# A change to a kernel

A Trainium2 kernel in Tile for eight cores. Each change is traced through the code before it is run; then its result is given, and at the end why.

## The inputs

From the reference program:

~~~python
kernel_name = 'mk_hybrid_d1_jaxref_r8_e5d653'
~~~

The reference program's inputs, by name, type and shape, before any split over the cores:

~~~text
L0_attn_a_x: bfloat16 [4, 1024, 128]
L0_attn_a_qkv_w: bfloat16 [384, 128]
L0_attn_a_qkv_b: bfloat16 [384]
L0_attn_a_out_w: bfloat16 [128, 128]
L0_attn_a_out_b: bfloat16 [128]
L0_attn_b_Wq_down: bfloat16 [128, 1024]
L0_attn_b_Wk_down: bfloat16 [128, 1024]
L0_attn_b_Wv_down: bfloat16 [128, 1024]
L0_attn_b_Wq_up_c: bfloat16 [64, 4]
L0_attn_b_Wq_up_e: bfloat16 [64, 4]
L0_attn_b_Wk_up_c: bfloat16 [64, 4]
L0_attn_b_Wk_up_e: bfloat16 [64, 4]
L0_attn_b_Wv_up: bfloat16 [64, 8]
L0_attn_b_Wc: bfloat16 [128, 128]
L0_ffn_W_exp: bfloat16 [128, 512]
L0_ffn_b_exp: bfloat16 [512]
L0_ffn_up_weights: bfloat16 [9, 256, 2, 2]
L0_ffn_up_bias: bfloat16 [512]
L0_ffn_down_weights: bfloat16 [9, 256, 2, 2]
L0_ffn_W_con: bfloat16 [512, 128]
L0_ffn_b_con: bfloat16 [128]
L0_ffn_down_bias: bfloat16 [128]
~~~

## The kernel

This version passes the check below. Parts that the changes do not touch are left out, as marked.

~~~python
import math
import ml_dtypes
import numpy as np
from concourse import bass, mybir
from concourse.libnrt import (
    TRN2_NUM_CORES_PER_NODE,
    PhysicalAddress,
    get_dma_mask_from_physical,
    logical_to_physical_core_id,
)
from concourse.kernels.custom_comms.operand import DstId, remote_transfer
F32 = mybir.dt.float32
BF = mybir.dt.bfloat16
ALU = mybir.AluOpType
ACTF = mybir.ActivationFunctionType
NODE = TRN2_NUM_CORES_PER_NODE
BF_NP = ml_dtypes.bfloat16
NBS = (3, 2)
CHUNKS = [[0, 1], [2], [3]]
OFFSET = 60.0
ALL8 = ("core_a", "core_b", "hbm")
def input_shard_spec():
    return {
        "L0_attn_b_Wq_down": (None, ALL8),
        "L0_attn_b_Wk_down": (None, ALL8),
        "L0_attn_b_Wv_down": (None, ALL8),
        "L0_ffn_W_exp": (ALL8, None),
        "L0_ffn_W_con": (None, ALL8),
    }
def _bf(a):
    return np.ascontiguousarray(np.asarray(a, dtype=np.float32).astype(BF_NP))
def _consts():
    c = {}
    ident = np.eye(128)
    sel = np.zeros((128, 4, 4, 32))
    sels = np.zeros((128, 4, 4, 32))
    for h in range(16):
        for d in range(8):
            sel[h * 8 + d, h // 4, h % 4, d] = 1
            sels[h * 8 + d, h // 4, h % 4, 8] = 1
    c["sel"] = _bf(np.concatenate([ident, sels.reshape(128, 512), sel.reshape(128, 512)], 1))
    tab = np.zeros((2, 128, 1536))
    dtab = np.zeros((2, 128, 17, 64))
    trig = np.zeros((2, 8, 2, 1024), dtype=np.float32)
    inv = (1.0 / np.float32(10000.0) ** (np.arange(0, 4, 2, dtype=np.float32) / np.float32(4))).astype(np.float32)
    fr = (np.arange(1024, dtype=np.float32)[:, None] * inv[None, :]).astype(np.float32)
    emb = np.concatenate([fr, fr], -1)
    cos, sin = np.cos(emb), np.sin(emb)
    for cc in range(2):
# ... lines 50 to 54 left out
        for j in range(4):
# ... lines 56 to 63 left out
            tab[cc, b + 20, 512:] = -OFFSET
        trig[cc, :4, 0, :] = 1
        trig[cc, 4:, 0, :] = cos[allt].T
        trig[cc, 4:, 1, :] = sin[allt].T
        kj = np.concatenate([64 * cc + np.arange(64), 64 * (1 - cc) + np.arange(64)])
        qi = 64 * cc + np.arange(64)
# ... lines 70 to 73 left out
    c["tab"] = _bf(tab.reshape(256, 1536))
    c["trig"] = np.ascontiguousarray(trig.reshape(16, 2048))
    c["dtab"] = _bf(dtab.reshape(256, 17 * 64))
    cols = np.zeros((128, 8), dtype=np.float32)
# ... lines 78 to 101 left out
def _phys(logical, node):
    return logical_to_physical_core_id(logical, node, trn_type="TRN2")
# ... lines 104 to 121 left out
def kernel(tc, ins, outs):
    nc = tc.nc
    C = _consts()
    dram = {k: nc.inline_tensor(v, name="c_" + k) for k, v in C.items()}
    G8 = [list(range(8))]
    v, sc, pe, gp = nc.vector, nc.scalar, nc.tensor, nc.gpsimd
    from collections import deque
    from contextlib import ExitStack
    es = ExitStack()
    with es:
        cp = es.enter_context(tc.sbuf_pool(name="const", bufs=1))
        wk = es.enter_context(tc.sbuf_pool(name="work", bufs=2))
# ... lines 134 to 137 left out
        def ct(name, shape, dt=BF):
            return cp.tile(shape, dt, name=name)
        def misc(dt=F32):
            return psM.tile([128, 512 if dt == F32 else 1024], dt, name="misc", tag="misc")
        def big(i):
            return psS[i].tile([128, NBS[i], 512], F32, name="S%d" % i, tag="S")
# ... lines 144 to 146 left out
        X = ct("X", [128, 2, 4, 128])
# ... lines 148 to 151 left out
        sc.dma_start(out=sel[:, 0:640], in_=dram["sel"][:, 0:640])
        for s_, eng, pid in ((0, nc.sync, pid_s), (1, sc, pid_a)):
# ... lines 154 to 162 left out
        sc.dma_start(out=brow[:], in_=ins["L0_attn_a_qkv_b"][:].unsqueeze(0))
        cols = ct("cols", [128, 8], F32)
        sc.dma_start(out=cols[:], in_=dram["cols"][:, :])
# ... lines 166 to 202 left out
        trig = ct("trig", [128, 2, 1024], F32)
# ... lines 204 to 213 left out
        WE = ct("WE", [128, 2, 16, 32])
# ... lines 215 to 227 left out
        def ln_stats(src, n, tag):
            st = wk.tile([128, n, 6], F32, name="st" + tag)
            mv = wk.tile([128, n, 2], F32, name="mv" + tag)
            ve = wk.tile([128, n], F32, name="ve" + tag)
            rs = wk.tile([128, n], F32, name="rs" + tag)
            for i in range(n):
                v.bn_stats(st[:, i, :], src[i])
            for i in range(n):
                v.bn_aggr(mv[:, i, :], st[:, i, :])
            v.tensor_scalar(ve[:], mv[:, :, 1], 1e-5, None, ALU.add)
            gp.tensor_tensor(rs[:], ve[:], nhalf[:, 0:n], op=ALU.pow)
            return mv, rs
        def gen_layernorm(src, n, dst, tag):
            mv, rs = ln_stats([src[:, i, :] for i in range(n)], n, tag)
            yield
            for i in range(n):
                v.tensor_scalar(dst[:, i, :], src[:, i, :], mv[:, i, 0:1], rs[:, i : i + 1], ALU.subtract, ALU.mult)
        def to_feature_major(src, n, dst):
            ps = misc(BF)
            for i in range(n):
                pe.transpose(ps[:, i * 128 : (i + 1) * 128], src[:, i, :], ident)
            v.tensor_copy(dst, ps[:, 0 : n * 128])
# ... lines 250 to 260 left out
        ps = misc(BF)
# ... lines 262 to 269 left out
        Z = ct("Z", [128, 2, 4, 2, 64])
        qc = ct("qc", [128, 512])
        prod = ct("prod", [128, 512])
        def norm_half(hf, mv, rs):
            norm_half_b(hf, norm_half_a(hf, mv, rs))
        def norm_half_a(hf, mv, rs):
            xn = wk.tile([128, 2, 2, 128], BF, name="xn")
            nm = wk.tile([128, 2], F32, name="nm")
            v.scalar_tensor_tensor(nm[:], mv[:, 2:4, 0], -1.0, rs[:, 2:4], op0=ALU.mult, op1=ALU.mult)
            for i in range(2):
                v.tensor_scalar(xn[:, 0, i], X[:, 0, 2 * hf + i], mv[:, i, 0:1], rs[:, i : i + 1], ALU.subtract, ALU.mult)
                sc.activation(xn[:, 1, i], X[:, 1, 2 * hf + i], ACTF.Identity, bias=nm[:, i : i + 1], scale=rs[:, 2 + i : 3 + i])
            return xn
        def norm_half_b(hf, xn):
            ps = misc(BF)
            for i in range(4):
                pe.transpose(ps[:, i * 128 : (i + 1) * 128], xn[:, i // 2, i % 2], ident)
            v.tensor_copy(Z[:, hf].rearrange("p k s r -> p s k r"), ps[:, 0:512].rearrange("p (s k r) -> p s k r", s=2, r=64))
        def stats_half(hf):
            return ln_stats([X[:, s_, 2 * hf + i] for s_ in range(2) for i in range(2)], 4, "x")
        def products(hf):
            c0 = 256 * hf
            ps, ps2 = misc(), misc()
            pe.matmul(ps[:, 0:256], wT[:, 0, :], Z[:, hf, :, 0], start=True, stop=True)
            pe.matmul(ps2[:, 0:256], wT[:, 1, :], Z[:, hf, :, 0], start=True, stop=True)
            v.tensor_scalar(qc[:, c0 : c0 + 256], ps[:, 0:256], bcol[:, 4:5], None, ALU.add)
            v.tensor_tensor(prod[:, c0 : c0 + 256], ps2[:, 0:256], qc[:, c0 : c0 + 256], op=ALU.mult)
        def prep_q(g, hf):
            ps = misc()[:, 0:256]
            c0, c1 = 256 * hf, 256 * hf + 256
            pe.matmul(ps, WE[:, 0, 4 * g : 4 * g + 4, :].rearrange("p h e -> p (h e)"), Z[:, hf, :, 0], start=True, stop=False)
            pe.matmul(ps, selsg(g), prod[:, c0:c1], start=False, stop=True)
            v.scalar_tensor_tensor(qlo[g][:, c0:c1], ps, bcol[:, g : g + 1], tab[:, c0:c1], op0=ALU.add, op1=ALU.add)
            v.tensor_scalar(qno[g][:, c0:c1], qlo[g][:, c0:c1], cols[:, 1:2], None, ALU.mult)
            v.tensor_scalar(qup[g][:, c0:c1], qlo[g][:, c0:c1], cols[:, 0:1], None, ALU.mult)
        def prep_k(g, half, h0, h1):
# ... lines 306 to 313 left out
            v.scalar_tensor_tensor(
# ... lines 315 to 318 left out
                op0=ALU.mult,
                op1=ALU.add,
            )
        def value_mm(ps, o, wv, z):
            pe.matmul(ps[:, o : o + 128], z.rearrange("p s r -> p (s r)"), wv, start=True, stop=True, skip_group_check=True)
        def prep_v(hf):
            ps = misc()
            for kb in range(4):
                value_mm(ps, kb * 128, wT[:, 2, :], Z[:, hf, kb])
            v.tensor_copy(vA[:, 4 * hf : 4 * hf + 4, :, 0:8], ps[:].rearrange("p (k h d) -> p k h d", h=16, d=8))
        def gen_prep(g):
            for half in range(2):
                prep_k(g, half, 0, 2)
                yield
            prep_q(g, 0)
            yield
        def gen_prep2():
            products(1)
            yield
            for g in range(4):
                prep_q(g, 1)
                yield
# ... lines 341 to 343 left out
        bvr = ct("bvr", [1, 128])
        gp.tensor_copy(brc[:, 0:512].rearrange("o (h e) -> o h e", h=16)[:, :, 0:8], bsrc[:, 0])
        gp.tensor_copy(brc[:, 512:640].rearrange("o (h d) -> o h d", h=16), bsrc[:, 0])
        gp.tensor_copy(bvr[:].rearrange("o (h d) -> o h d", h=16), bsrc[:, 2])
        for fin in fins:
            gp.memset(fin[:], 1.0)
        gp.memset(vB[:, :, :, 8:9], 1.0)
        bcol = ct("bcol", [128, 6], F32)
        norm_half(0, *mv0)
        xn1 = norm_half_a(1, *mv1)
        ps = misc()
        for t in range(6):
            lt = brc[:, 128 * t : 128 * t + 128] if t < 5 else bvr[:]
            pe.matmul(ps[:, t : t + 1], lt, ones[:, 0:1], start=True, stop=True, skip_group_check=True)
        v.tensor_copy(bcol[:], ps[:, 0:6])
        products(0)
# ... lines 360 to 363 left out
        def gen_start():
            prep_v(0)
            yield
            prep_k(0, 0, 1, 2)
            prep_k(0, 1, 1, 2)
            yield
            prep_v(1)
            yield
        class Part:
            pass
        seq = []
        def make_parts(ci, causal):
            qts = CHUNKS[ci]
            total = sum(min(128, 128 * qt + 128 - 64 * kb) for qt in qts for kb in range(2 * qt + 2)) if causal else 4096
            limit = min(512, -(-total // (-(-total // 512)) // 64) * 64)
# ... lines 379 to 381 left out
            if causal:
                halves = [t for t in todo if t[2] - t[1] == 64]
                todo = [t for t in todo if t not in halves]
                todo.insert(0, halves[0])
                if len(halves) > 1:
                    todo.insert(1 + (limit - 64) // 128, halves[1])
            for kb, lo, hi in todo:
                if True:
                    if used + hi - lo > limit:
                        banks.append((cur, used))
                        cur, used = [], 0
                    assert hi - lo == 128 or not used
                    cur.append((kb, lo, hi, used))
                    used += hi - lo
            banks.append((cur, used))
            info = []
            for slots, w in banks:
                runs, diags = [], []
                for kb, lo, hi, o in slots:
                    for t in range(lo // 64, hi // 64):
                        src = 3 if causal else (1 if t < kb else 2 if t == kb else 0)
                        oo = o + 64 * t - lo
                        r = runs[-1] if runs else None
                        if r and r[0] == kb and r[1] == src and r[3] == 64 * t and r[4] + r[3] - r[2] == oo:
                            r[3] = 64 * t + 64
                        else:
                            runs.append([kb, src, 64 * t, 64 * t + 64, oo])
                        if t == kb:
                            diags.append(oo)
                info.append((slots, w, runs, diags))
            if causal:
                order = [(h, b) for b in range(len(banks)) for h in range(16)]
            else:
                order = [(4 * g + j, b) for g in range(4) for b in range(len(banks)) for j in range(4)]
            parts = []
            while order:
                n = 1
                nb = NBS[len(seq) % 2]
                n = min(nb, len(order))
                p = Part()
                p.ent = [(h, b, info[b]) for h, b in order[:n]]
                order = order[n:]
                p.ci, p.causal, p.q0 = ci, causal, qts[0]
                p.first = p.last = False
                p.need = []
                p.si = len(seq) % 2
                p.pi = len(seq) % 4
                seq.append(p)
                parts.append(p)
            parts[0].first = parts[-1].last = True
            return parts
        def emit_qk(p):
            p.S = big(p.si)
            nr = max(len(e[2][2]) for e in p.ent)
            for ri in range(nr):
                for bi, (h, b, (slots, w, runs, diags)) in enumerate(p.ent):
                    if ri >= len(runs):
                        continue
                    kb, src, lo, hi, o = runs[ri]
                    g, r0 = h // 4, 32 * (h % 4)
                    qop = (qlo, qup, qno, qB)[src][g]
                    kop = (kB if p.causal else kA)[g]
                    pe.matmul(
                        p.S[:, bi, o : o + hi - lo],
                        kop[r0 : r0 + 32, kb].rearrange("p a r -> p (a r)"),
                        qop[r0 : r0 + 32, lo:hi],
                        start=(ri == 0),
                        stop=(ri == len(runs) - 1),
                        skip_group_check=True,
                    )
        def emit_exp(p):
            n = len(p.ent)
            p.P = Ps[p.pi][:, :, 64:576]
            p.P0 = Ps[p.pi]
            i = 0
            while i < n:
                j = i + 1
                w = p.ent[i][2][1]
                while j < n and p.ent[j][2][1] == w:
                    j += 1
                sc.activation(p.P[:, i:j, 0:w], p.S[:, i:j, 0:w], ACTF.Exp)
                i = j
            i = 0
            while i < n:
                j = i + 1
                while j < n and p.ent[j][1] == p.ent[i][1] and p.ent[j][0] == p.ent[j - 1][0] + 1:
                    j += 1
                h0 = p.ent[i][0]
                for o in p.ent[i][2][3]:
                    pd = p.P[:, i:j, o : o + 64]
                    if p.causal:
                        v.tensor_tensor(pd, pd, dtab[:, 16:17, :].to_broadcast([128, j - i, 64]), op=ALU.min)
                    else:
                        v.tensor_tensor(pd, pd, dtab[:, h0 : h0 + j - i, :], op=ALU.mult)
                i = j
        def emit_pv(p, acc):
            vt = vB if p.causal else vA
            jobs = []
            for bi, (h, b, (slots, w, runs, diags)) in enumerate(p.ent):
                for kb, lo, hi, o in slots:
                    jobs.append((any(o <= d < o + hi - lo for d in diags), bi, h, kb, lo, hi, o))
            jobs.sort(key=lambda t: t[0])
            for ji, (_, bi, h, kb, lo, hi, o) in enumerate(jobs):
                qt = lo // 128
                base = ((qt - p.q0) * 16 + h) * 9
                pe.matmul(
                    acc[:, base : base + 9],
                    p.P0[:, bi, o + hi - lo - 64 : o + hi - lo + 64],
                    vt[:, kb, h, :],
                    start=(p.first and ji == 0),
                    stop=False,
                    skip_group_check=True,
                )
        def new_acc():
            acc = psA.tile([128, 512], F32, name="acc", tag="acc")
            return acc
        def normalise(n, acc):
            av = acc[:, 0 : n * 144].rearrange("p (t h e) -> p t h e", t=n, h=16)
            rec = wk.tile([128, n, 16], F32, name="rec")
            v.reciprocal(rec[:], av[:, :, :, 8])
            ao = wk.tile([128, n, 16, 8], BF, name="ao")
            for i in range(n):
                v.tensor_tensor(ao[:, i], av[:, i, :, 0:8], rec[:, i, :].unsqueeze(2).to_broadcast([128, 16, 8]), op=ALU.mult)
            for lim, op in ((1e30, ALU.is_le), (1e-30, ALU.is_ge)):
                v.scalar_tensor_tensor(good[:, 0:n], av[:, :, :, 8], lim, good[:, 0:n], op0=op, op1=ALU.mult)
            return ao
        def gen_project(n, ao, wo, base_x, out_x):
            aT = wk.tile([128, n * 128], BF, name="aT")
            to_feature_major(ao[:].rearrange("p t h d -> p t (h d)"), n, aT[:])
            yield
            ps = misc()
            for i in range(n):
                pe.matmul(ps[:, i * 128 : (i + 1) * 128], aT[:, i * 128 : (i + 1) * 128], wo, start=True, stop=True, skip_group_check=True)
            v.tensor_tensor(out_x, ps[:, 0 : n * 128].rearrange("p (t d) -> p t d", t=n), base_x, op=ALU.add)
        woT = ct("woT", [128, 128])
        xb = ct("xb", [128, 4, 128], F32)
        fb = ct("fb", [128, 128], F32)
        ab = ct("ab", [128, 128], F32)
        def gen_bias():
            ps = misc(BF)
            pe.transpose(ps[:, 0:128], outw[:], ident)
            v.tensor_copy(woT[:], ps[:, 0:128])
            bvb = ct("bvb", [128, 128])
            v.tensor_copy(bvb[:], bcol[:, 5:6].to_broadcast([128, 128]))
            yield
            ps = misc()
            pe.matmul(ps[:, 0:128], ones[:], rows[:, 1, :], start=True, stop=False, skip_group_check=True)
            pe.matmul(ps[:, 0:128], ones[:], rows[:, 2, :], start=False, stop=True, skip_group_check=True)
            v.tensor_copy(fb[:], ps[:, 0:128])
            yield
            ps = misc()
            pe.matmul(ps[:, 0:128], bvb[:], woT[:], start=True, stop=False, skip_group_check=True)
            pe.matmul(ps[:, 0:128], ones[:], rows[:, 0, :], start=False, stop=True, skip_group_check=True)
            v.tensor_copy(ab[:], ps[:, 0:128])
            gp.tensor_tensor(xb[:], X[:, 0], ab[:].unsqueeze(1).to_broadcast([128, 4, 128]), op=ALU.add)
            yield
        F = {}
        def gen_fold():
# ... lines 540 to 561 left out
            yu = wk.tile([128, 4, 17], F32, name="yu")
            v.tensor_copy(yu[:], ps[:, 0:128].rearrange("p (c f) -> p c f", c=4)[:, :, 0:17])
            yd = wk.tile([128, 4, 16], F32, name="yd")
            gp.tensor_copy(yd[:], wcon[:])
            yield
            dco = ct("dco", [128, 2, 9, 4, 2], F32)
            for u in range(2):
                for s in (7, 8):
                    pat = "p (a b) k -> p a b k" if s == 7 else "p (b a) k -> p a b k"
                    d = dco[:, u, s].rearrange(pat, a=2)
                    w = bw2[:, u, s - 7]
                    gp.tensor_copy(d[:, :, :, 0], w[:, :, 0:4:3])
                    for bit in range(2):
                        off = (1 + bit) if u == 0 else (2 - bit)
                        gp.tensor_copy(d[:, :, bit, 1], w[:, :, off])
            for u in range(2):
                ps = misc()
                for s in range(7):
# ... lines 580 to 583 left out
                    for k in range(2):
                        pe.matmul(out[:, :, k], bsel[:, s, 0, :], w0[k], start=True, stop=False, skip_group_check=True)
                        pe.matmul(out[:, :, k], bsel[:, s, 1, :], w1[k], start=False, stop=True, skip_group_check=True)
                v.tensor_copy(dco[:, u, 0:7].rearrange("p s c k -> p (s c k)"), ps[:, 0:56])
                yield
# ... lines 589 to 592 left out
            v.tensor_copy(mine[:, 0:80], ps[:, 0:80])
            v.tensor_scalar(mine[:, 32:64], ps[:, 32:64], 1.0 / math.sqrt(8.0), None, ALU.mult)
            yield
            ys, ws = [yu, yd], (17, 16)
            for step in range(9):
                t1s = []
                for u in range(2):
                    s = step if u == 0 else 8 - step
                    t1 = wk.tile([128, 4, ws[u]], F32, name="t1%d" % u)
                    gp.tensor_tensor(t1[:], ys[u][:], dco[:, u, s, :, 0].unsqueeze(2).to_broadcast([128, 4, ws[u]]), op=ALU.mult)
                    t1s.append(t1)
                yps = []
                for u in range(2):
                    s = step if u == 0 else 8 - step
                    if s < 7:
                        st = 2**s
                        yp = wk.tile([128, 4, ws[u]], F32, name="yp%d" % u)
                        f = lambda t, a, b: t[a:b].rearrange("p c f -> p (c f)")
                        if st < 32:
                            v.stream_shuffle(f(yp, 0, 128), f(ys[u], 0, 128), [i ^ st for i in range(32)])
                        else:
                            for a in range(0, 128, st):
                                b = a ^ st
                                v.tensor_copy(f(yp, a, a + st), f(ys[u], b, b + st))
                        yps.append([(yp[:], slice(0, 4))])
                    elif s == 7:
                        yps.append([(ys[u][:, 1 - c :: 2, :], slice(c, 4, 2)) for c in range(2)])
                    else:
                        yps.append([(ys[u][:, 2 - 2 * c : 4 - 2 * c, :], slice(2 * c, 2 * c + 2)) for c in range(2)])
                yield
                t2s = []
                for u in range(2):
                    s = step if u == 0 else 8 - step
                    t2 = wk.tile([128, 4, ws[u]], F32, name="t2%d" % u)
                    for src, cs in yps[u]:
                        b_ = dco[:, u, s, cs, 1].unsqueeze(2).to_broadcast([128, src.shape[1], ws[u]])
                        v.tensor_tensor(t2[:, cs, :], src, b_, op=ALU.mult)
                    t2s.append(t2)
                for u in range(2):
                    yn = wk.tile([128, 4, ws[u]], F32, name="yn%d" % u)
                    gp.tensor_tensor(yn[:], t1s[u][:], t2s[u][:], op=ALU.add)
                    ys[u] = yn
                yield
# ... lines 636 to 638 left out
            beff = ct("beff", [128, 4], F32)
            ps = misc(BF)
            pe.transpose(ps[:, 0:4], upr[:], ident[0:4, 0:4])
            v.tensor_tensor(beff[:], yu[:, :, 16], ps[:, 0:4], op=ALU.add)
            allw = ct("allw", [128, 8, 208])
            with tc.collective(replica_groups=G8, shared_outs=[allw[:]], sems=1, stream="w") as cc:
                inc = cc.remote_dma_broadcast_einops(allw[:], mine[:], remote_sem=cc.sems[0], repeat="R p f -> S p R f")
                cc.wait_inc(cc.sems[0], inc, acquire=[allw[:]])
            wup = ct("wup", [128, 512])
            part = lambda o: allw[:, :, o : o + 16]
            wdnE = [part(144 + 16 * i) for i in range(4)]
            wupT = ct("wupT", [128, 4, 128])
            wBt = ct("wBt", [128, 4, 128])
            wB = [wBt[:, i, :] for i in range(4)] + [part(64)]
            for w_, o in ((wupT, 80), (wBt, 0)):
                gp.tensor_copy(w_[:].rearrange("p i (r f) -> p i r f", r=8), allw[:, :, o : o + 64].rearrange("p r (i f) -> p i r f", i=4))
            beffh = wk.tile([128, 4], BF, name="beffh")
            v.tensor_copy(beffh[:], beff[:])
            beffT = ct("beffT", [4, 128])
            ps = misc(BF)
            pe.transpose(ps[0:4, 0:128], beffh[:], ident)
            v.tensor_copy(beffT[:], ps[0:4, 0:128])
            F.update(wB=wB, wdnE=wdnE, beff=beff, wup=wup, beffT=beffT[:])
            for _ in range(3):
                yield
            ps = misc(BF)
            for cidx in range(4):
                pe.transpose(ps[:, cidx * 128 : cidx * 128 + 128], wupT[:, cidx, :], ident)
            v.tensor_copy(wup[:], ps[:, 0:512])
            yield
        def gen_ffn(xin, n, out):
            xfb = wk.tile([128, n, 128], F32, name="xfb")
            gp.tensor_tensor(xfb[:], xin, fb[:].unsqueeze(1).to_broadcast([128, n, 128]), op=ALU.add)
            xn = wk.tile([128, n, 128], BF, name="fxn")
            yield from gen_layernorm(xin, n, xn, "f")
            yield
            zf = wk.tile([128, n * 128], BF, name="fz")
            to_feature_major(xn, n, zf[:])
            yield
            hT = wk.tile([128, 4, n * 128], BF, name="hT")
            nc_ = 512 // (128 * n)
            nc_ = 1 if nc_ == 1 else 4 // n
            if n == 1:
                ps = misc()
                for c in range(4):
                    o = slice(c * 128, c * 128 + 128)
                    pe.matmul(ps[:, o], F["beffT"], ident[0:4, c : c + 1].to_broadcast([4, 128]), start=True, stop=False, skip_group_check=True)
                    pe.matmul(ps[:, o], F["wup"][:, o], zf[:], start=False, stop=True, skip_group_check=True)
                yield
                sc.activation(hT[:], ps[:].rearrange("p (c t) -> p c t", c=4), ACTF.Gelu)
            else:
                hp = w1.tile([128, 4, n * 128], F32, name="hp")
            for c in range(0, 4, nc_) if n > 1 else ():
                ps = misc()
                for i in range(nc_):
                    o = i * n * 128
                    pe.matmul(
                        ps[:, o : o + n * 128], F["wup"][:, (c + i) * 128 : (c + i) * 128 + 128], zf[:], start=True, stop=True, skip_group_check=True
                    )
                v.tensor_tensor(
                    hp[:, c : c + nc_, :],
                    ps[:, 0 : nc_ * n * 128].rearrange("p (c t) -> p c t", c=nc_),
                    F["beff"][:, c : c + nc_].unsqueeze(2).to_broadcast([128, nc_, n * 128]),
                    op=ALU.add,
                )
                yield
            if n > 1:
                sc.activation(hT[:], hp[:], ACTF.Gelu)
            yield
            ps = misc()
            for i in range(n):
                for cidx in range(4):
                    pe.matmul(
                        ps[:, i * 128 : i * 128 + 128],
                        hT[:, cidx, i * 128 : i * 128 + 128],
                        F["wdnE"][cidx],
                        start=(cidx == 0),
                        stop=(cidx == 3),
                        skip_group_check=True,
                    )
            v.tensor_tensor(out, ps[:, 0 : n * 128].rearrange("p (t d) -> p t d", t=n), xfb[:], op=ALU.add)
        nC = len(CHUNKS)
        zBo = ct("zBo", [128, 512])
        zB = [ct("zB%d" % i, [128, 2 * len(q), 2, 64]) for i, q in enumerate(CHUNKS)]
        zBt = [ct("zBt%d" % i, [128, 128 * len(q)]) for i, q in enumerate(CHUNKS)]
        x1 = ct("x1", [128, 4, 128], F32)
        x2 = ct("x2", [128, 4, 128], F32)
        x3 = ct("x3", [128, 4, 128], F32)
        xout = ct("xout", [128, 528])
        def rope(z, wi, tc_, ts_, o):
            n = o.shape[-1]
            ps = misc()
            pa, pr = ps[:, 0:256], ps[:, 256:512]
            pe.matmul(pa[:, :n], F["wB"][wi], z, start=True, stop=True, skip_group_check=True)
            pe.matmul(pr[:, :n], F["wB"][wi + 1], z, start=True, stop=True, skip_group_check=True)
            t1 = wk.tile([128, 256], F32, name="rt1")
            t2 = wk.tile([128, 256], F32, name="rt2")
            sh = lambda ap: ap[:, :n] if len(tc_.shape) == 2 else ap[:, :n].rearrange("p (i c r) -> p i c r", c=2, r=64)
            v.tensor_tensor(sh(t1), sh(pa), tc_, op=ALU.mult)
            v.tensor_tensor(sh(t2), sh(pr), ts_, op=ALU.mult)
            v.tensor_tensor(o, t1[:, :n], t2[:, :n], op=ALU.add)
        def gen_middle(ci, ao):
            qts = CHUNKS[ci]
            n = len(qts)
            a, b = qts[0], qts[-1] + 1
            c0, c1 = 128 * a, 128 * b
            w = c1 - c0
            need("bias")
            yield from gen_project(n, ao, woT[:], xb[:, a:b, :], x1[:, a:b, :])
            need("fold")
            yield from gen_ffn(x1[:, a:b, :], n, x2[:, a:b, :])
            xn = wk.tile([128, n, 128], BF, name="fxn")
            yield from gen_layernorm(x2[:, a:b, :], n, xn, "f")
            yield
            to_feature_major(xn, n, zBo[:, c0:c1])
            other = zBt[ci]
            with tc.collective(replica_groups=G8, shared_outs=[other[:]], sems=1, stream="z%d" % ci) as cc:
                for arm in tc.SwitchCoreId([mybir.EngineType.Pool], n=2 * NODE):
                    ne = _send(tc, cc, arm, (arm.logical % 8) ^ 1, zBo[:, c0:c1], other[:])
                cc.wait_inc(cc.sems[0], ne, acquire=[other[:]])
            for s_, z in enumerate((zBo[:, c0:c1], other[:])):
                gp.tensor_copy(zB[ci][:, :, s_], z.rearrange("p (k r) -> p k r", r=64))
            yield
            qcb, kob, ktb = (wk.tile([128, 256], BF, name=nm_)[:, 0:w] for nm_ in ("qcb", "kob", "ktb"))
            rope(zBo[:, c0:c1], 0, trig[:, 0, c0:c1], trig[:, 1, c0:c1], qcb)
            yield
            rope(zBo[:, c0:c1], 2, trig[:, 0, c0:c1], trig[:, 1, c0:c1], kob)
            prb = wk.tile([128, 256], BF, name="prb")
            v.tensor_tensor(prb[:, :w], qcb, kob, op=ALU.mult)
            yield
            ng = 512 // w
            def exp_k(src, half):
                for g in range(0, 4, ng):
                    ps = misc()
                    for i in range(ng):
                        pe.matmul(ps[:, i * w : i * w + w], selg(g + i), src, start=True, stop=True, skip_group_check=True)
                    v.tensor_scalar(
                        kBall[:, g : g + ng, c0 // 64 : c1 // 64, half, :],
                        ps[:].rearrange("p (g k r) -> p g k r", g=ng, r=64),
                        cols[:, 2:3],
                        None,
                        ALU.add,
                    )
                    yield
            yield from exp_k(kob, 0)
            for g in range(0, 4, ng):
                ps = misc()
                for i in range(ng):
                    pe.matmul(ps[:, i * w : i * w + w], selg(g + i), qcb, start=True, stop=False, skip_group_check=True)
                    pe.matmul(ps[:, i * w : i * w + w], selsg(g + i), prb[:, :w], start=False, stop=True, skip_group_check=True)
                v.tensor_scalar(qBall[:, g : g + ng, c0:c1], ps[:].rearrange("p (g q) -> p g q", g=ng), cols[:, 3:4], None, ALU.add)
                yield
            rope(other[:], 2, trig[:, 0, 512 + c0 : 512 + c1], trig[:, 1, 512 + c0 : 512 + c1], ktb)
            yield
            for k0 in range(2 * a, 2 * b, 4):
                k1 = min(k0 + 4, 2 * b)
                ps = misc()
                for kb in range(k0, k1):
                    value_mm(ps, (kb - k0) * 128, F["wB"][4], zB[ci][:, kb - c0 // 64])
                v.tensor_copy(vB[:, k0:k1, :, 0:8], ps[:, 0 : 128 * (k1 - k0)].rearrange("p (k h d) -> p k h d", h=16, d=8))
                yield
            yield from exp_k(ktb, 1)
        def gen_last_project(ci, ao):
            qts = CHUNKS[ci]
            n = len(qts)
            a, b = qts[0], qts[-1] + 1
            yield from gen_project(n, ao, wc[:], x2[:, a:b, :], x3[:, a:b, :])
        def gen_last(ci, a, b):
            n = b - a
            e0, e1 = 128 * a, 128 * b
            if ci == nC - 1:
                e1 += 16
                v.tensor_tensor(xout[:, 512:528], good[:, 0], good[:, 1], op=ALU.mult)
            yield from gen_ffn(x3[:, a:b, :], n, xout[:, 128 * a : 128 * b].rearrange("p (t d) -> p t d", d=128))
            fin = fins[ci == nC - 1]
            with tc.collective(replica_groups=G8, shared_outs=[fin[:]], sems=1, stream="f%d" % ci) as cc:
                for arm in tc.SwitchCoreId([mybir.EngineType.Pool], n=2 * NODE):
                    r = arm.logical % 8
                    _send(tc, cc, arm, 0, xout[:, e0:e1], fin[:, r])
                    if r == 0:
                        lg = arm.logical % NODE
                        node = arm.node_id_4 & 1
                        total = 0
                        for s in range(8):
                            total += bin(get_dma_mask_from_physical(_phys(lg + s, node), _phys(lg, node))).count("1")
                        cc.wait_inc(cc.sems[0], total, acquire=[fin[:]])
            ov = outs[0][:, :, :].rearrange("b (T a c r) d -> c a T r b d", T=4, a=2, c=2, r=64)
            fv = fin[:, :, 0 : n * 128].rearrange("p (b c) (T d) -> p c T b d", c=2, d=128)
            lastc = ci == nC - 1
            for c_ in range(2):
                for a_ in range(2):
                    for T in range(a, b):
                        eng = (nc.sync, sc, nc.sync, gp)[2 * c_ + a_] if lastc else nc.sync
                        eng.dma_start(out=ov[c_, a_, T], in_=fv[64 * a_ : 64 * a_ + 64, c_, T - a])
        lanes = (deque(), deque())
        done = set()
        def step(lane):
            while lanes[lane]:
                name, gen = lanes[lane][0]
                try:
                    next(gen)
                    return True
                except StopIteration:
                    done.add(name)
                    lanes[lane].popleft()
            return False
        def need(name):
            while name not in done:
                (lane,) = [i for i in range(2) if any(q == name for q, _ in lanes[i])]
                step(lane)
        parts = []
        for causal in (False, True):
            for ci in range(nC):
                ps_ = make_parts(ci, causal)
                for p in ps_:
                    if causal:
                        p.need.append("mid%d" % ci)
                    else:
                        if any(sl[0] >= 4 for e in p.ent for sl in e[2][0]):
                            p.need.append("start")
                        for h, _, _ in p.ent:
                            if h >= 4:
                                p.need.append("prep%d" % (h // 4))
                        if ci:
                            p.need.append("prep_q2")
                parts += ps_
        lanes[0].append(("start", gen_start()))
        for g in range(1, 4):
            lanes[0].append(("prep%d" % g, gen_prep(g)))
            if g == 2:
                lanes[0].append(("bias", gen_bias()))
        lanes[0].append(("prep_q2", gen_prep2()))
        lanes[1].append(("fold", gen_fold()))
        emitted = 0
        def ahead(i):
            nonlocal emitted
            while emitted < len(parts) and emitted <= i:
                for nm_ in parts[emitted].need:
                    need(nm_)
                emit_qk(parts[emitted])
                emitted += 1
        ahead(1)
        pending = []
        def flush():
            while pending:
                p = pending.pop(0)
                emit_pv(p, p.acc)
                if p.last:
                    ao = normalise(len(CHUNKS[p.ci]), p.acc)
                    if p.causal:
                        lanes[1].append(("proj%d" % p.ci, gen_last_project(p.ci, ao)))
                        if p.ci == nC - 2:
                            lanes[1].append(("last%d" % p.ci, gen_last(p.ci, 0, CHUNKS[p.ci][-1] + 1)))
                        elif p.ci == nC - 1:
                            lanes[1].append(("last%d" % p.ci, gen_last(p.ci, CHUNKS[p.ci][0], 4)))
                    else:
                        lane = 0 if len(lanes[0]) <= len(lanes[1]) else 1
                        lanes[lane].append(("mid%d" % p.ci, gen_middle(p.ci, ao)))
        for t, p in enumerate(parts):
            if any(q.startswith("mid") and q not in done for q in p.need):
                flush()
            ahead(t)
            if p.first:
                flush()
                acc = new_acc()
            p.acc = acc
            emit_exp(p)
            if t < 2:
                step(0)
            nxt = t + 2
            if nxt < len(parts) and all(q in done or not q.startswith("mid") for q in parts[nxt].need):
                ahead(nxt)
            flush()
            pending.append(p)
            step(0)
            if t >= 2:
                step(1)
        flush()
        while step(0) or step(1):
            pass
        order.close()
        bad = ct("bad", [1, 1], mybir.dt.int32)
        okp = ct("okp", [128, 1])
        onec = ct("onec", [128, 1])
        gp.memset(onec[:], 1.0)
        v.tensor_reduce(okp[:], fins[1][:, :, 512 - cut : 528 - cut], axis=mybir.AxisListType.XY, op=ALU.min)
        ps = misc()
        pe.matmul(ps[0:1, 0:1], okp[:], onec[:], start=True, stop=True)
        v.tensor_scalar(bad[:], ps[0:1, 0:1], 127.5, None, ALU.is_lt)
        flag = nc.values_load(bad[0:1, 0:1], min_val=0, max_val=1)
        def run(gen):
            for _ in gen:
                pass
        def safe_attention(qC, kC, V, causal, O):
            with tc.For_i(0, 16) as h:
                pick = wk.tile([128, 8], BF, name="pick")
                v.tensor_copy(pick[:], ident[:, bass.ds(h * 8, 8)])
                sl = wk.tile([128, 1], F32, name="slope")
                v.tensor_copy(sl[:], slopes[:, bass.ds(h, 1)])
                Vh = wk.tile([128, 8, 8], BF, name="Vh")
                v.tensor_copy(Vh[:], V[:, :, bass.ds(h * 8, 8)])
# ... lines 940 to 944 left out
                Oh = wk.tile([128, 8, 8], BF, name="Oh")
                for i in range(8):
                    S = big(i % 2)
# ... lines 948 to 951 left out
                    sb = w1.tile([128, 1024], F32, name="sb")
                    if causal:
                        v.tensor_tensor(sb[:], Sv, later[:, o : o + 1024], op=ALU.add)
                    else:
                        v.scalar_tensor_tensor(sb[:], far[:, o : o + 1024], sl[:], Sv, op0=ALU.mult, op1=ALU.add)
                    mx = wk.tile([128, 1], F32, name="mx")
                    v.tensor_reduce(mx[:], sb[:], axis=mybir.AxisListType.X, op=ALU.max)
                    v.tensor_scalar(mx[:], mx[:], -1.0, None, ALU.mult)
                    P = w1.tile([128, 1024], BF, name="Ps")
                    den = wk.tile([128, 1], F32, name="den")
                    sc.activation(P[:], sb[:], ACTF.Exp, bias=mx[:], accum_out=den[:])
                    ps = misc(BF)
                    for kb in range(8):
                        pe.transpose(ps[:, 128 * kb : 128 * kb + 128], P[:, 128 * kb : 128 * kb + 128], ident)
                    PT = w1.tile([128, 8, 128], BF, name="PT")
# ... lines 967 to 970 left out
                    v.reciprocal(den[:], den[:])
                    v.tensor_scalar(Oh[:, i, :], po[:, 0:8], den[:], None, ALU.mult)
                v.tensor_copy(O[:, :, bass.ds(h * 8, 8)], Oh[:])
        def safe_z(src, zT):
            for i in range(0, 8, 2):
                xn = wk.tile([128, 2, 128], BF, name="sxn")
                run(gen_layernorm(src[:, i : i + 2, :], 2, xn, "f"))
                to_feature_major(xn, 2, zT[:, 128 * i : 128 * i + 256])
        def safe_values(zT, wv, V):
            for i in range(8):
                ps = misc()
                pe.matmul(ps[:, 0:128], zT[:, 128 * i : 128 * i + 128], wv, start=True, stop=True)
                v.tensor_copy(V[:, i, :], ps[:, 0:128])
        def safe_out(O, wo, src, dst, bias):
            for i in range(0, 8, 2):
                run(gen_project(2, O[:, i : i + 2, :].rearrange("p t (h d) -> p t h d", d=8), wo, src[:, i : i + 2, :], dst[:, i : i + 2, :]))
                if bias is not None:
                    v.tensor_tensor(dst[:, i : i + 2, :], dst[:, i : i + 2, :], bias[:].unsqueeze(1).to_broadcast([128, 2, 128]), op=ALU.add)
        with tc.If(flag != 0):
            far = ct("far", [128, 1920], F32)
            nc.sync.dma_start(out=far[:], in_=dram["far"][:, :])
            later = ct("later", [128, 1920])
            nc.sync.dma_start(out=later[:], in_=dram["later"][:, :])
            qh = ct("qh", [8, 1024])
            kh = ct("kh", [8, 1024])
            slopes = ct("slopes", [128, 16], F32)
            for h in range(16):
                gp.memset(slopes[:, h : h + 1], -(0.5**h))
            xs = ct("xs", [128, 8, 128])
            zT = ct("zT", [128, 1024])
            qC = ct("qC", [128, 1024])
            kC = ct("kC", [128, 1024])
            V = ct("V", [128, 8, 128])
            O = ct("O", [128, 8, 128])
            y = [ct("y%d" % i, [128, 8, 128], F32) for i in range(2)]
            yo = ct("yo", [128, 8, 128])
            with tc.For_i(0, 4) as b:
                nc.sync.dma_start(out=xs[:], in_=x[:, :, :].rearrange("b (i p) d -> b p i d", p=128)[bass.ds(b, 1)].rearrange("o p i d -> (o p) i d"))
                safe_z(xs, zT)
                for c in range(2):
                    cs = slice(512 * c, 512 * c + 512)
                    ps = misc()
                    pe.matmul(ps[:], wT[:, 0, :], zT[:, cs], start=True, stop=True)
                    v.tensor_scalar(qC[:, cs], ps[:], bcol[:, 4:5], None, ALU.add)
                    ps = misc()
                    pe.matmul(ps[:], wT[:, 1, :], zT[:, cs], start=True, stop=True)
                    v.tensor_copy(kC[:, cs], ps[:])
                safe_values(zT, wT[:, 2, :], V)
                safe_attention(qC, kC, V, False, O)
                safe_out(O, woT[:], xs, y[0], ab)
                for i in range(0, 8, 2):
                    run(gen_ffn(y[0][:, i : i + 2, :], 2, y[1][:, i : i + 2, :]))
                safe_z(y[1], zT)
                tv = trig[:].rearrange("p k (c i r) -> p k i c r", c=2, r=64)
                for i in range(0, 8, 2):
                    cs = slice(128 * i, 128 * i + 256)
                    rope(zT[:, cs], 0, tv[:, 0, i : i + 2], tv[:, 1, i : i + 2], qC[:, cs])
                    rope(zT[:, cs], 2, tv[:, 0, i : i + 2], tv[:, 1, i : i + 2], kC[:, cs])
                safe_values(zT, F["wB"][4], V)
# ... lines 1030 to 1037 left out
~~~

## The check

Each version is built for the chip and then run in the instruction-level simulator with its race detector on. The run must end, and the outputs must be finite and agree with the reference within bounds. A version can fail by a data race, a semaphore race, a deadlock, NaN or inf, wrong values, a read of memory that it has not written, or a refusal by the build. The simulator fills memory that was never written with NaN and refuses most reads of bytes that still belong to an earlier tile. Tile gives a tile its slot at its first write; tiles of one tag take their slots in the order in which the code first writes them, while other ready work may be reordered; a deadlock over slots is found when the kernel is built.

## Change 1, to the kernel above

~~~diff
--- before.py
+++ after.py
@@ -17,6 +17,7 @@
 BF_NP = ml_dtypes.bfloat16
 NBS = (3, 2)
 CHUNKS = [[0, 1], [2], [3]]
+PACE = 0.8
 OFFSET = 60.0
 ALL8 = ("core_a", "core_b", "hbm")
 def input_shard_spec():
@@ -426,6 +427,7 @@
                 p.need = []
                 p.si = len(seq) % 2
                 p.pi = len(seq) % 4
+                p.length = sum(e[2][1] for e in p.ent) / 1200.0
                 seq.append(p)
                 parts.append(p)
             parts[0].first = parts[-1].last = True
@@ -666,7 +668,7 @@
                 pe.transpose(ps[:, cidx * 128 : cidx * 128 + 128], wupT[:, cidx, :], ident)
             v.tensor_copy(wup[:], ps[:, 0:512])
             yield
-        def gen_ffn(xin, n, out):
+        def gen_ffn(xin, n, out, hold=lambda: False):
             xfb = wk.tile([128, n, 128], F32, name="xfb")
             gp.tensor_tensor(xfb[:], xin, fb[:].unsqueeze(1).to_broadcast([128, n, 128]), op=ALU.add)
             xn = wk.tile([128, n, 128], BF, name="fxn")
@@ -701,6 +703,8 @@
                     F["beff"][:, c : c + nc_].unsqueeze(2).to_broadcast([128, nc_, n * 128]),
                     op=ALU.add,
                 )
+                yield
+            while hold():
                 yield
             if n > 1:
                 sc.activation(hT[:], hp[:], ACTF.Gelu)
@@ -760,9 +764,25 @@
                 gp.tensor_copy(zB[ci][:, :, s_], z.rearrange("p (k r) -> p k r", r=64))
             yield
             qcb, kob, ktb = (wk.tile([128, 256], BF, name=nm_)[:, 0:w] for nm_ in ("qcb", "kob", "ktb"))
-            rope(zBo[:, c0:c1], 0, trig[:, 0, c0:c1], trig[:, 1, c0:c1], qcb)
-            yield
-            rope(zBo[:, c0:c1], 2, trig[:, 0, c0:c1], trig[:, 1, c0:c1], kob)
+            if n == 1:
+                ps = misc()
+                for i, wi in enumerate((0, 2, 1, 3)):
+                    pe.matmul(ps[:, i * 128 : i * 128 + 128], F["wB"][wi], zBo[:, c0:c1], start=True, stop=True, skip_group_check=True)
+                rt = [wk.tile([128, 2, 128], F32, name="rr%d" % i) for i in range(2)]
+                qk = wk.tile([128, 2, 128], BF, name="qk")
+                for i in range(2):
+                    v.tensor_tensor(
+                        rt[i][:],
+                        ps[:, 256 * i : 256 * i + 256].rearrange("p (k t) -> p k t", k=2),
+                        trig[:, i, c0:c1].unsqueeze(1).to_broadcast([128, 2, 128]),
+                        op=ALU.mult,
+                    )
+                v.tensor_tensor(qk[:], rt[0][:], rt[1][:], op=ALU.add)
+                qcb, kob = qk[:, 0], qk[:, 1]
+            else:
+                rope(zBo[:, c0:c1], 0, trig[:, 0, c0:c1], trig[:, 1, c0:c1], qcb)
+                yield
+                rope(zBo[:, c0:c1], 2, trig[:, 0, c0:c1], trig[:, 1, c0:c1], kob)
             prb = wk.tile([128, 256], BF, name="prb")
             v.tensor_tensor(prb[:, :w], qcb, kob, op=ALU.mult)
             yield
@@ -803,13 +823,13 @@
             n = len(qts)
             a, b = qts[0], qts[-1] + 1
             yield from gen_project(n, ao, wc[:], x2[:, a:b, :], x3[:, a:b, :])
-        def gen_last(ci, a, b):
+        def gen_last(ci, a, b, hold):
             n = b - a
             e0, e1 = 128 * a, 128 * b
             if ci == nC - 1:
                 e1 += 16
                 v.tensor_tensor(xout[:, 512:528], good[:, 0], good[:, 1], op=ALU.mult)
-            yield from gen_ffn(x3[:, a:b, :], n, xout[:, 128 * a : 128 * b].rearrange("p (t d) -> p t d", d=128))
+            yield from gen_ffn(x3[:, a:b, :], n, xout[:, 128 * a : 128 * b].rearrange("p (t d) -> p t d", d=128), hold)
             fin = fins[ci == nC - 1]
             with tc.collective(replica_groups=G8, shared_outs=[fin[:]], sems=1, stream="f%d" % ci) as cc:
                 for arm in tc.SwitchCoreId([mybir.EngineType.Pool], n=2 * NODE):
@@ -828,7 +848,7 @@
             for c_ in range(2):
                 for a_ in range(2):
                     for T in range(a, b):
-                        eng = (nc.sync, sc, nc.sync, gp)[2 * c_ + a_] if lastc else nc.sync
+                        eng = (nc.sync, sc)[a_]
                         eng.dma_start(out=ov[c_, a_, T], in_=fv[64 * a_ : 64 * a_ + 64, c_, T - a])
         lanes = (deque(), deque())
         done = set()
@@ -879,6 +899,7 @@
                 emitted += 1
         ahead(1)
         pending = []
+        now, stepped = 0.0, [-9.0, -9.0]
         def flush():
             while pending:
                 p = pending.pop(0)
@@ -888,9 +909,9 @@
                     if p.causal:
                         lanes[1].append(("proj%d" % p.ci, gen_last_project(p.ci, ao)))
                         if p.ci == nC - 2:
-                            lanes[1].append(("last%d" % p.ci, gen_last(p.ci, 0, CHUNKS[p.ci][-1] + 1)))
+                            lanes[0].append(("last%d" % p.ci, gen_last(p.ci, 0, CHUNKS[p.ci][-1] + 1, lambda: t < len(parts) - 1)))
                         elif p.ci == nC - 1:
-                            lanes[1].append(("last%d" % p.ci, gen_last(p.ci, CHUNKS[p.ci][0], 4)))
+                            lanes[1].append(("last%d" % p.ci, gen_last(p.ci, CHUNKS[p.ci][0], 4, lambda: False)))
                     else:
                         lane = 0 if len(lanes[0]) <= len(lanes[1]) else 1
                         lanes[lane].append(("mid%d" % p.ci, gen_middle(p.ci, ao)))
@@ -910,12 +931,15 @@
                 ahead(nxt)
             flush()
             pending.append(p)
+            now += p.length
+            for lane in range(2):
+                if (lane == 0 or t >= 2) and now - stepped[lane] >= PACE:
+                    if step(lane):
+                        stepped[lane] = now
+        flush()
+        while lanes[0] or lanes[1]:
+            step(1)
             step(0)
-            if t >= 2:
-                step(1)
-        flush()
-        while step(0) or step(1):
-            pass
         order.close()
         bad = ct("bad", [1, 1], mybir.dt.int32)
         okp = ct("okp", [128, 1])
~~~

### Trace

1. The diff, hunk by hunk.
 - `PACE = 0.8` and `p.length` are host numbers used only while tracing.
 - `gen_ffn` gains `hold` and a `while hold(): yield` before the wide Gelu. It touches no buffer.
 - `gen_middle` for n == 1 has a fused rope: one `misc` bank, and new `wk` tags `rr0`, `rr1` and `qk`.
 - `gen_last` takes `hold` and passes it on.
 - The output DMAs go to `(nc.sync, sc)[a_]`.
 - `flush` appends `last1` to lane 0 instead of lane 1, with a hold lambda. `proj1` stays in lane 1, and `last2` stays in lane 1.
 - The main loop paces the steps. The tail loop steps lane 1, then lane 0.

2. `p.length` divides the summed bank widths by 1200. Three banks of 512 give 1.28, two give 0.853, and two of 448 give 0.747. So one part sometimes falls short of 0.8, and any two consecutive full parts exceed it. `now` and `stepped` are assigned and used in the kernel body itself, so no `nonlocal` is needed. Names close here.

3. Can the hold spin for ever? The lambda reads `t`, a cell of `kernel`. `flush` does not assign `t`, so it follows `for t, p in enumerate(parts)`. After the loop `t == len(parts) - 1`, the lambda is false and the generator goes on. A spin inside `need` would require a needed name behind `last1` in lane 0. The last `mid` is appended when non-causal chunk 2 ends, before any causal part ends, so nothing needed stands behind `last1`. The tail `while lanes[0] or lanes[1]` runs until both are empty. No hang here.

4. Fused rope. `ps = misc()` is [128, 512] fp32, which is 2 KiB and one bank. The four matmuls write columns 0:128, 128:256, 256:384 and 384:512 with weights 0, 2, 1, 3, each with start and stop. The Trainium skill states that a starting matmul clears the bank's bits, not its data. No group accumulates later, so the earlier quarters survive.
 - `rt[0]` takes columns 0:256 (q and k plain) times `trig[:, 0]`. `rt[1]` takes 256:512 (q and k rotated) times `trig[:, 1]`.
 - Their sum gives `qk[:, 0]` = q and `qk[:, 1]` = k, matching `rope(..., 0, ...)` and `rope(..., 2, ...)`.
 - Each vector instruction has one PSUM input and one SBUF input, or two SBUF inputs starting at partition 0. This is legal.
 - The early `qcb` and `kob` tiles are unused for n == 1. `ktb` is still written by the later `rope`.
 - New space is 2 tags × 1 KiB × 2 slots plus 512 B × 2, which is 5 KiB per partition. The whole total cannot be formed from the printed lines.

5. Output DMAs. `a_` of 0 or 1 selects sync or scalar; both may issue plain DMAs. Destinations differ by `c_, a_, T`. Each reads `fin`, which the collective acquires. This closes.

6. Lane move. `last1` reads `x3[:, 0:3, :]`, with `b = CHUNKS[1][-1] + 1 = 3`. Who writes those tiles? `proj0` writes `x3[:, 0:2]` and `proj1` writes `x3[:, 2:3]`, through `gen_last_project`. Before the change `proj1` stood before `last1` in the same deque, and that order was the only guarantee. Now they stand in separate deques. The question is whether `proj1` is traced to its end before `last1` starts.

7. How many steps does each need? `gen_project` transposes into `aT` and yields. Only its second `next` emits `v.tensor_tensor(out_x, ...)`, the write of `x3[:, 2]`. The first `next` of `last1` runs `gen_ffn`'s `gp.tensor_tensor(xfb[:], xin, ...)` and then `bn_stats` on every `src[:, i, :]`, all before the first yield. So lane 1 must be stepped through `proj1` twice before lane 0 touches `last1` once. The hold sits after the `hp` writes, so it does not delay that read.

8. The trip where both are appended. Let T be the last causal part of chunk 1, and take t = T + 1, the first part of chunk 2, with need `mid2`.
 - Case a, `mid2` done: `ahead(t)` needs nothing, `if p.first: flush()` appends `proj1` and `last1`, then `emit_exp`, then `for lane in range(2)` with lane 0 first.
 - Case b, `mid2` not done: the first `flush()` appends both, then `ahead(t)` runs `need("mid2")`.

9. Case b with `mid2` in lane 0. `step(0)` catches its StopIteration, pops it, and the `while lanes[lane]` goes on to the next generator. That is `last1`, whose first `next` runs inside the same call. `proj1` has not been stepped at all.

10. Case a. Does pacing keep lane 0 back? `stepped[0]` is set only when `step` returns True. The call that finishes `mid2` on an otherwise empty lane returns False and leaves it unchanged. `mid2` finished at t ≤ T, so its last true step was at T - 1 or earlier, or inside `need`, which does not set `stepped`. Two parts lie between: T, plus the first of chunk 2. By step 2 even 0.747 + 0.747 passes 0.8, unless T is a one-entry remainder. With 32 entries taken 2, 3, 2, 3 the remainder has 2, whose widths for chunk 1 (total 704, limit 384) still give over 0.5, so the sum passes 0.8. Lane 0 therefore steps, and steps before lane 1.

11. If `mid2` were in lane 1 and unfinished, `need` would at most fall through to the first `next` of `proj1`, which only writes `aT`. Then lane 0, idle since its earlier work ended, steps `last1`. The write of `x3[:, 2]` is still missing.

12. What does Tile make of it? Dependencies follow the traced order, so the later write by `proj1` becomes a write after the read, and it cannot feed `xfb`. `x3` is `ct("x3", ...)` in the one-slot const pool. `proj0` stands behind `mid1` at worst in lane 1 and is stepped during the roughly 13 causal parts of chunk 1, so the tile has its slot. Its third 128-column group is untouched. No earlier tile is printed as owning those bytes, so the simulator's NaN fill is what is read.

13. Effect. `xfb[:, 2]` is NaN and `bn_stats` of group 2 gives NaN. From there NaN enters `rs`, `fxn`, the transpose, `hp`, Gelu and `xout[:, 256:384]`, which is sent to the output. `bad` tests only the `good` columns, so the safe branch would not hide it.

14. Weighing. The hold, fused rope and DMA engines close. The lane split breaks the order of `proj1` before `last1` on every traced path: `last1` reads `x3[:, 2]` before any write. It may be labelled a read of unwritten memory, but the bytes hold the NaN fill, and NaN is met at the first arithmetic on them. The forecast is failure by NaN on the way.

Verdict before the run: it produces NaN or inf (chance of passing: 5 in 100).

### Result

The version read memory that it had not written, or went out of bounds.

~~~text
concourse.bass_interp.WorkerFailure: Worker process crashed during simulation: 1 (exit code 1), 2 (exit code 1), 3 (exit code 1), 4 (exit code 1)
Worker 1 raised RuntimeError: Attempt to read data for sbuf tensor x3_352 (id: 88) accessed memory that's partially uninitialized
(The other workers' errors are in this exception's `raised`, and on stderr.)
~~~

## Trying a fix

Steps 7 to 9 found this: `x3_352` (id 88) is `x3`, "partially uninitialized" because group 2 awaits `proj1`. A repair must finish tracing `proj1` first. `need("proj%d" % ci)` at the head of `gen_last` does so in either lane and keeps the lane split.

~~~diff
--- before.py
+++ after.py
@@ -825,4 +825,5 @@
             yield from gen_project(n, ao, wc[:], x2[:, a:b, :], x3[:, a:b, :])
         def gen_last(ci, a, b, hold):
+            need("proj%d" % ci)
             n = b - a
             e0, e1 = 128 * a, 128 * b
~~~

`last1` now steps lane 1 until `proj1` is in `done`, and `proj0` stands ahead of it there, so all of `x3[:, 0:3]` is written before the first read. For `last2` the call finds `proj2` done. The risk is the two-slot `xfb` and `fxn` tags shared by `last1` and `last2`, where two live tiles fit, and any re-entry of a running generator, which needs a lane 1 generator stepping lane 0; none does so that late. Chance of passing: 86 in 100.

The patched version passed the check.

The run confirms that tracing `proj1` to its end before `last1` reads `x3` clears the refused read; the patched version was not run on a chip. The patch cures the fault and keeps the lane split. It gives up pacing there, because `need` steps lane 1 without regard to `PACE`. Appending `last1` to lane 1 again would also restore the order, but would undo the lane move. The run does not prove the other hunks singly.

## Why change 1 failed

The deciding rule comes from the code: a deque runs first in, first out, and across the two lanes an order comes only from `need` or from the order in which the loops step the lanes. Before the change both generators stood in lane 1, so the deque protected the read. Tile keeps the traced order of conflicting accesses, so a later write cannot feed an earlier read. A chip would compute chunk 1's group 2 from stale SBUF bytes and send a wrong output (not run).

The trace in hindsight. The cause was right, but the forecast outcome, NaN, was wrong: the message is a refused uninitialized read. Steps 6 to 9 decided the cause, and the patched version bears out the missing order. The runs do not tell case a of step 8 from case b.

Step 12, "the simulator's NaN fill is what is read", is false: the read was refused. Step 13's "`xfb[:, 2]` is NaN" and step 14's "failure by NaN on the way" fall with it.

Step 11's "fall through to the first `next` of `proj1`" is false: `proj0` joined the lane before `proj1`, so with `mid2` unfinished ahead of it, `proj0` comes next.

Step 10's widths rest on `make_parts`, partly left out. The results leave step 4's space doubt to the build, which finished.

To carry over. When a change moves one generator to another work queue, list every tile it reads at its first step and check that each writer has by then been traced, because it stands ahead in the same queue, because the stepping order always finishes it first, or because an explicit `need` forces it.
